# A change to a kernel

A Trainium2 kernel in raw Bass. Each change is traced through the code before it is run; then its result is given, and at the end why.

## The inputs

From the reference program:

~~~python
kernel_name = 'mk_vit_tower_d2_tok_img512_r4_03a5ab'
~~~

The reference program's inputs, by name, type and shape:

~~~text
x: float32 [64, 3, 224, 224]
L0_tok_W_main: float32 [64, 768]
L0_tok_b_main: float32 [64]
L0_tok_W_sx: float32 [16, 768]
L0_tok_b_sx: float32 [16]
L0_tok_W_sy: float32 [16, 768]
L0_tok_b_sy: float32 [16]
L0_tok_ln_g: float32 [128]
L0_tok_ln_b: float32 [128]
L0_attn_A: float32 [128]
L0_attn_B: float32 [128, 128]
L0_attn_C: float32 [128, 128]
L0_attn_D: float32 [128, 128]
L0_attn_Wg: float32 [128, 128]
L0_attn_bias_h: float32 [128]
L0_attn_bias_y: float32 [128]
L0_ffn_W: float32 [7, 160, 160]
L0_ffn_b: float32 [7, 160]
L1_attn_W_ih: float32 [256, 128]
L1_attn_W_hh: float32 [256, 256]
L1_attn_b_ih: float32 [256]
L1_attn_b_hh: float32 [256]
L1_attn_W_out: float32 [128, 256]
L1_attn_b_out: float32 [128]
L1_ffn_W1: float32 [8, 128, 256]
L1_ffn_b1: float32 [8, 256]
L1_ffn_W2: float32 [8, 256, 128]
L1_ffn_b2: float32 [8, 128]
L1_ffn_Wg: float32 [128, 8]
L1_ffn_bg: float32 [8]
~~~

## The kernel

This version passes the check below. Parts that the changes do not touch are left out, as marked.

~~~python
from contextlib import ExitStack
import concourse.bass as bass
import numpy as np
from concourse import mybir
F32 = mybir.dt.float32
BF16 = mybir.dt.bfloat16
U32 = mybir.dt.uint32
I32 = mybir.dt.int32
ALU = mybir.AluOpType
ACT = mybir.ActivationFunctionType
AX = mybir.AxisListType
P = 128
B, SIDE, PATCH = 64, 14, 16
ROW = B * SIDE
HALF = ROW // 2
TILES = ROW // P
KC = 3 * PATCH * PATCH // P
PADDED = B * (SIDE + 1)
GROUP = 4
NE = 8
TOKENS = SIDE * ROW
TS = 256
MT = TS // P
CAP = TOKENS + TS
NTILES = (TOKENS + NE * (TS - 1)) // TS
WIDE = 2 * P + 4
WEXP = 4 * P + 4
NBUF = 8
NFIN = 4
NOWHERE = 60000.0
EPS = 1e-5
HSCALE = float(P) ** -0.5
SPANS = ((0, 4), (4, TILES))
V_TOKB, V_A, V_BH, V_BY, V_BO, NVEC = range(6)
LOOP = (2, 8)
LINKS = 38
POOL_LINKS = 10
PLAN = [
    ["e", "o0"],
    ["finish_tok", "gates0", "o1"],
    ["open0", "gates1"],
    ["open1", "h4", "xp1"],
    ["scan", "d", "project0a"],
    ["h4_add", "project0b", "xp2"],
    ["h4_stats", "y0", "y1"],
    ["h2", "tok_stats", "project0c"],
    ["h2_add", "n1", "z5n", "z5", "xp3"],
    ["h2_stats", "project1a"],
    ["logits"],
    ["pick", "h1_stats", "z3n", "project1b"],
    ["z3", "prefix", "project1c"],
    ["place", "z1n", "xp0"],
]
JOBS = {"e": (("e", 0), ("e", 1), 1), "gates0": (("sigmoid", 0), ("inputs", 0), 1),
        "gates1": (("sigmoid", 1), ("inputs", 1), 1), "o0": (("o", 0), -1), "o1": (("o", 1), -1),
# ... lines 56 to 59 left out
PER_ROW = {"e": 2, "sigmoid": 2, "inputs": 2, "o": 2, "h4": 2, "y": 2, "h2": 2, "d": 2, "z5": 2,
           "logits": 1, "z3": 2, "prefix": 1, "project0": 1, "project1": 1}
GENERAL = 4
class Row:
    def __init__(self, base, off):
        self.base, self.off, self.par = base, off, off % 2
    def valid(self):
        return not isinstance(self.base, int) or 0 <= self.base + self.off < SIDE
    def shift(self, by):
        return Row(self.base, self.off + by)
    def first(self):
        return isinstance(self.base, int) and self.base + self.off == 0
    def early(self):
        return isinstance(self.base, int) and self.base + self.off < 2
    def index(self):
        return self.base + self.off
    def count(self, per_row, n):
        return self.base * per_row + (self.off * per_row + n)
    def pair_count(self, per_row):
        if isinstance(self.base, int):
            return per_row * ((self.base + self.off) // 2 + 1)
        return self.base * (per_row // 2) + per_row * (self.off // 2 + 1)
def bank_turns():
    turns = []
    for name in (name for group in PLAN for name in group if name in JOBS):
        *jobs, off = JOBS[name]
        turns += [(kind, number, off) for kind, number in jobs]
    return turns
def bank_of(kind, job):
    return [t[:2] for t in TURNS].index((kind, job)) % GENERAL
TURNS = bank_turns()
def build(nc, x, w_tok, w_attn, vectors, rows_gb, w_ih, w_hh, w_out, b_rnn, w_gate, b_gate,
          ident, first_ids, triangle, experts, places, out):
    with ExitStack() as ctx:
        def sb(name, shape, dt=F32):
            return ctx.enter_context(nc.sbuf_tensor(name, shape, dt))
        def psum(name):
            return ctx.enter_context(nc.psum_tensor(name, [P, 512], F32))
        def sem(name):
            return ctx.enter_context(nc.semaphore(name))
# ... lines 100 to 103 left out
        a_minus_1 = sb("a_minus_1", [P, 1])
# ... lines 105 to 120 left out
        free = sb("free", [P, NE])
# ... lines 122 to 127 left out
        sh = [sb(f"sh{i}", [P, PADDED]) for i in range(2)]
        tok = [sb(f"tok{i}", [P, ROW]) for i in range(2)]
        tokT = sb("tokT", [P, TILES, P])
        h1 = sb("h1", [P, TILES, P])
        z1 = sb("z1", [P, TILES, P])
        z1f = sb("z1f", [P, ROW])
        gate = sb("gate", [P, ROW])
        inp = sb("inp", [P, ROW])
        first_term = sb("first_term", [P, B])
        hs = [sb(f"hs{i}", [P, ROW]) for i in range(2)]
        ys = sb("ys", [P, ROW])
        h2 = sb("h2", [P, TILES, P])
        h3 = [sb(f"h3_{i}", [P, TILES, P]) for i in range(2)]
        z3 = sb("z3", [P, TILES, P])
        z3f = sb("z3f", [P, ROW])
        hr = [sb(f"hr{i}", [P, SIDE, 2, B]) for i in range(2)]
        hparts = [sb(f"hparts{i}", [P, 3, 2, B], BF16) for i in range(2)]
        rest = sb("rest", [P, 2, B])
# ... lines 146 to 152 left out
        place = sb("place", [P, TILES, NE])
# ... lines 154 to 161 left out
        tilef = {n: sb("tilef_" + n, [1, NTILES]) for n in ("place", "expert", "any")}
        tileu = {n: sb("tileu_" + n, [1, NTILES], U32) for n in ("place", "expert")}
        freeu = sb("freeu", [1, NE], U32)
# ... lines 165 to 168 left out
        after = NBUF * MT * WIDE
        fin = [flat[0][:, after + i * TS:after + (i + 1) * TS].rearrange("p (m f) -> p m f", f=P)
               for i in range(NFIN)]
        after = NBUF * WEXP
# ... lines 173 to 181 left out
        scale = {k: sb("scale_" + k, [P, TILES]) for k in ("tok", "h1", "h2", "h4", "h3")}
# ... lines 183 to 187 left out
        bank = [psum(f"bank{i}") for i in range(GENERAL)]
        pbank = [psum(f"pbank{i}") for i in range(2)]
        rbank = [psum(f"rbank{i}") for i in range(2)]
# ... lines 191 to 196 left out
        did = {p: sem("did_" + p) for p in PER_ROW}
        left = {p: sem("left_" + p) for p in PER_ROW}
        tok_done = sem("tok_done")
        stepped = sem("stepped")
        state_done = sem("state_done")
        part_done = [sem(f"part_done{i}") for i in range(3)]
        split_done = sem("split_done")
        bparts_in = sem("bparts_in")
        xp_done = sem("xp_done")
        v = {n: sem("v_" + n) for n in ("logits", "place")}
        moments_done = {k: sem("moments_" + k) for k in ("tok", "h1", "h2", "h4")}
        scaled = {k: sem("scaled_" + k) for k in ("tok", "h1", "h2", "h4")}
        affine = sem("affine")
        n1_done, z1_done, z3_done, h3_done, z5_done = (
            sem(n + "_done") for n in ("n1", "z1", "z3", "h3", "z5"))
        scattered = [sem("scattered0"), sem("scattered1")]
        tables_done, pads_in = sem("tables_done"), sem("pads_in")
        tile_in = [sem(f"tile_in{i}") for i in range(NBUF)]
        t_z, t_zt, t_h, t_hid, t_hid1, t_y, t_yt, t_o, t_fin = (
            sem("t_" + n) for n in ("z", "zt", "h", "hid", "hid1", "y", "yt", "o", "fin"))
# ... lines 217 to 223 left out
        def wv(i):
            return vec[:, i:i + 1]
        def slot(eng, s, piece, before_step):
            for j, group in enumerate(PLAN):
                if s.valid():
                    before_step(s, j)
                for name in group:
                    piece(s, name)
        def all_slots(eng, piece, step, before=lambda: None, steady=lambda: None):
            for n in range(-4, LOOP[0] + 1):
                slot(eng, Row(0, n), piece, step)
            before()
            with eng.Fori(LOOP[0], LOOP[1] - 1, 2) as base:
                for n in range(2):
                    slot(eng, Row(base, n + 1), piece, step)
                steady()
            for n in range(LOOP[1] + 1, SIDE + 1):
                slot(eng, Row(0, n), piece, step)
        def write_pads(eng, some):
            eng.wait_ge(tables_done, 1)
            for i in range(2):
                eng.wait_ge(scattered[i], 16 * TILES * SIDE // 2)
            for e in some:
                at = eng.value_load(freeu[0:1, e:e + 1], min_val=0, max_val=NE * CAP - TS)
                eng.dma_start(places[bass.ds(at, TS), :].rearrange("(p m) f -> p m f", m=MT),
                              pad[:]).then_inc(pads_in, 16)
        block = ctx.enter_context(nc.Block())
        @block.sync
        def _(sp):
            sp.dma_start(wtok[:], w_tok).then_inc(wtok_in, 16)
            sp.dma_start(xs[0][:], x[0]).then_inc(x_in[0], 16)
            for dst, src in [(wattn, w_attn), (vec, vectors), (gb, rows_gb), (wih, w_ih),
                             (whh, w_hh), (wout, w_out), (brow, b_rnn), (wgate, w_gate),
                             (bgate, b_gate), (eye, ident), (ids, first_ids), (tri32, triangle)]:
                sp.dma_start(dst[:], src).then_inc(weights_in, 16)
            sp.dma_start(xs[1][:], x[1]).then_inc(x_in[1], 16)
            sp.wait_ge(split_done, 1)
# ... lines 261 to 263 left out
            def piece(s, name):
# ... lines 265 to 269 left out
                if name == "finish_tok":
                    f, nxt = s.shift(2), s.shift(3)
                    if f.valid():
# ... lines 273 to 277 left out
                        s_in = shifts_in[f.par]
                        sp.dma_start(dst[64:80, 0:PADDED - 1], mine[80:96, 2:]).then_inc(s_in, 16)
                        sp.dma_start(dst[80:96, :], mine[64:80, 0:PADDED]).then_inc(s_in, 16)
                        below = yp[nxt.par][112:128, 1:] if nxt.valid() else zeros[0:16, :]
                        sp.dma_start(dst[96:112, :], below).then_inc(s_in, 16)
                        if nxt.valid():
                            if not f.first():
                                sp.wait_ge(tok_done, f.count(1, 0))
                            sp.dma_start(sh[nxt.par][112:128, :], mine[96:112, 1:])\
                                .then_inc(shifts_in[nxt.par], 16)
            all_slots(sp, piece, lambda s, j: None)
            write_pads(sp, range(0, NE, 2))
            sp.wait_ge(pads_in, 16 * NE)
            def load(t, i, first):
                if not first:
                    sp.wait_ge(t_fin, t - NBUF + 1)
                at = sp.value_load(tileu["place"][0:1, bass.ds(t, 1)], min_val=0,
                                   max_val=NE * CAP - TS)
                sp.dma_start(rows[i][:], places[bass.ds(at, TS), :].rearrange(
                    "(p m) f -> p m f", m=MT)).then_inc(tile_in[i], 16)
                e = sp.value_load(tileu["expert"][0:1, bass.ds(t, 1)], min_val=0, max_val=NE - 1)
                sp.dma_start(wexp[i][:], experts[bass.ds(e, 1), :, :].rearrange(
                    "e p w -> (e p) w")).then_inc(tile_in[i], 16)
# ... lines 301 to 306 left out
        def _(pe):
            pe.wait_ge(wtok_in, 16)
            def claim(s, name, job):
                t = [turn[:2] for turn in TURNS].index((name, job))
                before = [(s, b) for b in range(t - GENERAL, -1, -GENERAL)]
                before += [(s.shift(-1), b) for b in reversed(range(len(TURNS)))
                           if b % GENERAL == t % GENERAL]
                for at, b in before:
                    p, j, off = TURNS[b]
                    if at.shift(off).valid():
                        pe.wait_ge(left[p], at.shift(off).count(PER_ROW[p], j + 1))
                        break
                return bank[t % GENERAL]
            def transposes(s, r, name, src):
                for c, (a, b) in enumerate(SPANS):
                    dst = claim(s, name, c)
                    for m in range(a, b):
                        ins = pe.transpose(dst[:, (m - a) * P:(m - a + 1) * P], src(m), eye[:])
                    ins.then_inc(did[name], 1)
            def piece(s, name):
# ... lines 327 to 359 left out
                if name in ("y0", "y1") and u.valid():
# ... lines 361 to 366 left out
                    pe.matmul(dst[:, 0:HALF], wattn[:, 2, :],
                              hs[u.par][:, c * HALF:(c + 1) * HALF],
                              start=False, stop=True).then_inc(did["y"], 1)
                if name == "h2" and u.valid():
                    pe.wait_ge(left["y"], u.count(2, 2))
                    transposes(s, u, "h2", lambda m: ys[:, m * P:(m + 1) * P])
                if name == "z3" and u.valid():
                    pe.wait_ge(z3_done, u.count(1, 1))
                    transposes(s, u, "z3", lambda m: z3[:, m, :])
                if name in ("o0", "o1") and w.valid():
                    c = int(name[1])
                    pe.wait_ge(state_done, w.count(SIDE, SIDE))
                    dst = claim(s, "o", c)
                    for k in range(2):
                        states = hr[w.par][:, :, k, c * B // 2:(c + 1) * B // 2]\
                            .rearrange("p j b -> p b j")
                        ins = pe.matmul(dst[:, 0:HALF], wout[:, k, :], states,
                                        start=(k == 0), stop=(k == 1))
                    ins.then_inc(did["o"], 1)
                if name == "h4" and w.valid():
                    pe.wait_ge(left["o"], w.count(2, 2))
                    transposes(s, w, "h4", lambda m: os_[:, m * P:(m + 1) * P])
                if name == "z5" and w.valid():
# ... lines 390 to 399 left out
                if name == "prefix" and w.valid():
# ... lines 401 to 408 left out
                    for m in range(TILES):
                        ins = pe.matmul(dst[:, wide:wide + NE], ones[:],
                                        onehotb[:, m * NE:(m + 1) * NE],
                                        start=False, stop=(m == TILES - 1), skip_group_check=True)
                    ins.then_inc(did[name], 1)
            def inputs_of_group(r, g):
                if not r.valid():
                    return
                j = g * GROUP
                n = min(GROUP, SIDE - j)
                if g == 0:
                    pe.wait_ge(left["z3"], r.count(2, 2))
                last = r.count(SIDE, j - GROUP) if g else r.count(SIDE, -(SIDE % GROUP))
                if g or not r.first():
                    if not (r.first() and g == 1):
                        pe.wait_ge(state_done, last)
                inputs = z3f[:].rearrange("p (b j) -> p j b", j=SIDE)[:, j:j + n, :]
                at = rbank[g % 2][:].rearrange("p (j m b) -> p j m b", m=2, b=B)
                for m in range(2):
                    pe.matmul(at[:, 0:n, m, :], wih[:, m, :], inputs,
                              start=(m == 0), stop=False, skip_group_check=True)
                for m in range(2):
                    ins = pe.matmul(at[:, 0:n, m, :], bparts[:, m * P:(m + 1) * P],
                                    ones3[:, 0:n * B].rearrange("p (j b) -> p j b", b=B),
                                    start=False, stop=True, skip_group_check=True)
                ins.then_inc(xp_done, 1)
            def step(s, j):
                if s.first() and j == 0:
                    return
                base = (j % GROUP) * 2 * B
                for part in range(3):
                    pe.wait_ge(part_done[part], s.count(SIDE, j))
                    for m in range(2):
                        for k in range(2):
                            for other in range(3 - part):
                                ins = pe.matmul(
                                    rbank[j // GROUP % 2][:, base + m * B:base + (m + 1) * B],
                                    whhp[other][:, k, m, :],
                                    hparts[(j + 1) % 2][:, part, k, :],
                                    start=False, stop=True, skip_group_check=True)
                ins.then_inc(stepped, 1)
            all_slots(pe, piece, step)
            def turn(t, i, z, mid, y):
# ... lines 452 to 495 left out
        def _(act):
            act.wait_ge(weights_in, 16 * 12)
            act.wait_ge(zeroed, 1)
            def leave(r, name, job, dst, src, func=ACT.Identity, **kw):
                act.wait_ge(did[name], r.count(PER_ROW[name], job + 1))
                nc.scalar.activation(dst, src, func, **kw).then_inc(left[name], 1)
            def turn_bank(name, job):
                return bank[bank_of(name, job)]
            def leave_transposes(r, name, dst):
                for c, (a, b) in enumerate(SPANS):
                    leave(r, name, c, dst(a, b), turn_bank(name, c)[:, 0:(b - a) * P])
            def normalise(dst, src, key):
                for m in range(TILES):
                    ins = nc.scalar.activation(dst[:, m, 0:P], src[:, m, :], ACT.Identity,
                                               bias=shift[key][:, m:m + 1],
                                               scale=scale[key][:, m:m + 1])
                return ins
            def piece(s, name):
# ... lines 514 to 537 left out
                    c = int(name[1])
                    leave(u, "y", c, ys[:, c * HALF:(c + 1) * HALF],
                          turn_bank("y", c)[:, 0:HALF], bias=byscaled[:, 0:1], scale=HSCALE)
                if name == "n1" and d.valid():
                    if not d.first():
                        act.wait_ge(left["h2"], d.count(2, 0))
                    act.wait_ge(scaled["tok"], d.count(1, 1))
                    normalise(h1, tokT, "tok").then_inc(n1_done, 1)
                if name == "z1n" and d.valid():
                    act.wait_ge(scaled["h1"], d.count(1, 1))
                    if not d.first():
                        act.wait_ge(did["e"], d.count(2, 0))
                    normalise(z1, h1, "h1").then_inc(z1_done, 1)
                if name == "z3n" and u.valid():
                    act.wait_ge(scaled["h2"], u.count(1, 1))
                    if not u.first():
                        act.wait_ge(did["z3"], u.count(2, 0))
                    normalise(z3, h2, "h3").then_inc(z3_done, 1)
                    if not u.early():
                        act.wait_ge(left["h4"], u.count(2, -2))
                    normalise(h3[u.par], h2, "h2").then_inc(h3_done, 1)
                if name == "z5n" and w.valid():
                    act.wait_ge(scaled["h4"], w.count(1, 1))
                    mine = zh[w.par]
                    normalise(mine, mine[:, :, P:2 * P], "h4").then_inc(z5_done, 1)
                if name == "z3" and u.valid():
                    if not u.first():
                        act.wait_ge(xp_done, u.count(4, 0))
                    leave_transposes(u, "z3", lambda a, b: z3f[:, a * P:b * P])
                if name in ("o0", "o1") and w.valid():
# ... lines 568 to 574 left out
            def tile_z(t, n, first):
                act.wait_ge(t_z, t + 1)
                if not first:
                    act.wait_ge(t_h, 2 * (t - 1))
                nc.scalar.activation(zt[n % 2][:], bank[n % 2][:, 0:TS], ACT.Identity)\
                    .then_inc(t_zt, 1)
            def tile_rest(t, i, first):
                act.wait_ge(t_h, 2 * t + 1)
                if not first:
                    act.wait_ge(t_y, t - 1)
                nc.scalar.activation(hid[i % 2][:, 0, :], pbank[0][:, 0:TS], ACT.Relu,
                                     bias=wexp[i][:, 4 * P:4 * P + 1]).then_inc(t_hid, 1)
                act.wait_ge(t_y, t + 1)
                if not first:
                    act.wait_ge(t_o, t - 1)
                nc.scalar.activation(yt[i % 2][:], bank[2 + i % 2][:, 0:TS], ACT.Identity,
                                     bias=wexp[i][:, 4 * P + 2:4 * P + 3]).then_inc(t_yt, 1)
# ... lines 592 to 604 left out
        def _(pool):
            links = [0]
            def link(ins, s):
                links[0] += 1
                ins.then_inc(pool_chain, 1)
                if isinstance(s.base, int):
                    pool.wait_ge(pool_chain, links[0])
                else:
                    pool.wait_ge(pool_chain, (s.base - LOOP[0]) * POOL_LINKS + links[0])
            links_before = [0]
            def steady():
                turns = (LOOP[1] - LOOP[0]) // 2
                assert links[0] - links_before[0] == 2 * POOL_LINKS, links[0] - links_before[0]
                links[0] += (turns - 1) * 2 * POOL_LINKS
            pool.wait_ge(weights_in, 16 * 12)
            pool.wait_ge(consts_done, 1)
            def carry(cell=0, count=carried):
                nc.gpsimd.tensor_tensor(carrier[:, cell:cell + 1], carrier[:, 2:3],
                                        carrier[:, 2:3], ALU.add).then_inc(count, 1)
            def small(dst, a, b, op):
                return nc.gpsimd.tensor_tensor(dst[:], a[:], b[:], op)
            def scale_and_shift(s, r, key):
                pool.wait_ge(moments_done[key], r.count(1, 1))
                link(small(scale[key], veps[key], minus_half, ALU.pow), s)
                small(shift[key], minus_mean[key], scale[key], ALU.mult).then_inc(scaled[key], 1)
            def piece(s, name):
                u, w, d = s.shift(1), s.shift(-1), s.shift(2)
                if name == "tok_stats" and d.valid():
                    scale_and_shift(s, d, "tok")
                if name == "n1" and d.valid():
                    g = gb[:, 0, :].unsqueeze(1).broadcast_to([P, TILES, P])
                    b = gb[:, 1, :].unsqueeze(1).broadcast_to([P, TILES, P])
                    pool.wait_ge(n1_done, d.count(1, 1))
                    nc.gpsimd.tensor_tensor(h1[:], h1[:], g, ALU.mult).then_inc(affine, 1)
                    pool.wait_ge(affine, d.count(2, 1))
                    nc.gpsimd.tensor_tensor(h1[:], h1[:], b, ALU.add).then_inc(affine, 1)
                if name == "h1_stats" and d.valid():
                    scale_and_shift(s, d, "h1")
                if name == "h2_stats" and u.valid():
# ... lines 644 to 647 left out
                    link(nc.gpsimd.tensor_tensor(veps["h3"][:], veps["h3"][:], mv["h2"][:, :, 1],
                                                 ALU.mult), s)
# ... lines 650 to 667 left out
            def tile_out(t, i):
                pool.wait_ge(t_fin, t + 1)
                if not isinstance(t, int) or t:
                    pool.wait_ge(t_carried, t)
                carry(1, t_carried)
                for m in range(MT):
                    nc.gpsimd.indirect_dma_start(
                        out, bass.IndirectOffsetOnAxis(ap=fid[i % NFIN][:, m:m + 1], axis=0),
                        fin[i % NFIN][:, m, :], None, bounds_check=TOKENS - 1,
                        oob_is_err=False).then_inc(out_done[i % NFIN], 16)
# ... lines 678 to 685 left out
        def _(dve):
            links = [0]
            def link(ins, s=Row(0, 0)):
                links[0] += 1
                ins.then_inc(dve_chain, 1)
                if isinstance(s.base, int):
                    dve.wait_ge(dve_chain, links[0])
                else:
                    dve.wait_ge(dve_chain, (s.base - LOOP[0]) * LINKS + links[0])
# ... lines 695 to 729 left out
            def turn_bank(name, job):
                return bank[bank_of(name, job)]
            links_before = [0]
            def steady():
                turns = (LOOP[1] - LOOP[0]) // 2
                assert links[0] - links_before[0] == 2 * LINKS, links[0] - links_before[0]
                links[0] += (turns - 1) * 2 * LINKS
            def moments(s, key, src):
                for m in range(TILES):
                    ins = dve.bn_stats(stats[key][:, m, :], src[:, m, :])
                link(ins, s)
                dve.memset(scratch[:], 0.0).then_inc(scratched, 1)
                for m in range(TILES):
                    ins = dve.bn_aggr(mv[key][:, m, :], stats[key][:, m, :])
                link(ins, s)
                dve.tensor_scalar(minus_mean[key][:], mv[key][:, :, 0], -1.0, None, ALU.mult)
                dve.tensor_scalar(veps[key][:], mv[key][:, :, 1], EPS, None, ALU.add)\
                    .then_inc(moments_done[key], 1)
            def piece(s, name):
                u, w, d = s.shift(1), s.shift(-1), s.shift(2)
                if name == "finish_tok" and d.valid():
                    dve.wait_ge(shifts_in[d.par], d.pair_count(64))
                    dve.wait_ge(left["project1"], d.count(1, 1))
                    if not d.early():
                        dve.wait_ge(did["d"], d.count(2, -2))
                    own = yp[d.par][64:128, 1:].rearrange("p (b j) -> p b j", j=SIDE + 1)
                    other = sh[d.par][64:128, :].rearrange("p (b j) -> p b j", j=SIDE + 1)
                    dve.scalar_tensor_tensor(
                        tok[d.par][64:128, :].rearrange("p (b j) -> p b j", j=SIDE),
                        own[:, :, 0:SIDE], vec[64:128, 0:1], other[:, :, 0:SIDE],
                        ALU.add, ALU.add).then_inc(tok_done, 1)
                if name == "tok_stats" and d.valid():
                    dve.wait_ge(left["d"], d.count(2, 2))
                    moments(s, "tok", tokT)
                if name == "h1_stats" and d.valid():
                    dve.wait_ge(affine, d.count(2, 2))
                    moments(s, "h1", h1)
                if name in ("open0", "open1") and u.valid():
                    c = int(name[4])
                    cols = slice(c * HALF, (c + 1) * HALF)
                    dve.wait_ge(left["sigmoid"], u.count(2, c + 1))
                    link(dve.tensor_scalar(gate[:, cols], gate[:, cols], 0.05, 0.95,
                                           ALU.max, ALU.min), s)
                    dve.wait_ge(did["inputs"], u.count(2, c + 1))
                    dve.scalar_tensor_tensor(inp[:, cols], turn_bank("inputs", c)[:, 0:HALF],
                                             wv(V_BH), gate[:, cols], ALU.add, ALU.mult)\
                        .then_inc(left["inputs"], 1)
                if name == "scan" and u.valid():
                    dve.wait_ge(left["inputs"], u.count(2, 2))
                    link(dve.tensor_scalar(gate[:], gate[:], a_minus_1[:, 0:1], 1.0,
                                           ALU.mult, ALU.add), s)
                    a3 = gate[:].rearrange("p (b j) -> p b j", j=SIDE)
                    b3 = inp[:].rearrange("p (b j) -> p b j", j=SIDE)
                    if not u.first():
                        before = hs[1 - u.par][:].rearrange("p (b j) -> p b j", j=SIDE)
# ... lines 785 to 787 left out
                    link(dve.memset(a3[:, :, 0], 0.0), s)
                    if not u.early():
                        dve.wait_ge(did["y"], u.count(2, -2))
                    dve.tensor_tensor_scan(hs[u.par][:], gate[:], inp[:], 0.0, ALU.mult, ALU.add)\
                        .then_inc(scan_done, 1)
                    dve.wait_ge(scan_done, u.count(1, 1))
                if name == "h2_add" and u.valid():
                    if not u.first():
                        dve.wait_ge(h3_done, u.count(1, 0))
                    for c, (a, b) in enumerate(SPANS):
                        dve.wait_ge(did["h2"], u.count(2, c + 1))
                        dve.tensor_tensor(h2[:, a:b, :], h1[:, a:b, :],
                                          turn_bank("h2", c)[:, 0:(b - a) * P].rearrange(
                                              "p (m f) -> p m f", f=P), ALU.add)\
                            .then_inc(left["h2"], 1)
                if name == "h2_stats" and u.valid():
                    dve.wait_ge(left["h2"], u.count(2, 2))
                    moments(s, "h2", h2)
                if name == "h4_add" and w.valid():
                    mine = zh[w.par]
                    if not w.early():
                        dve.wait_ge(scattered[w.par], w.pair_count(16 * TILES) - 16 * TILES)
                    dve.wait_ge(h3_done, w.count(1, 1))
                    for c, (a, b) in enumerate(SPANS):
                        dve.wait_ge(did["h4"], w.count(2, c + 1))
# ... lines 813 to 841 left out
                if name == "place" and w.valid():
# ... lines 843 to 848 left out
                    dve.tensor_tensor(free[:], free[:], src[:, wide:wide + NE], ALU.add)\
                        .then_inc(left["prefix"], 1)
                    link(dve.tensor_tensor(place[:], place[:], onehot[:], ALU.mult), s)
                    link(dve.tensor_reduce(placef[:], place[:], AX.X, ALU.add), s)
                    if not w.early():
                        dve.wait_ge(scattered[w.par], w.pair_count(16 * TILES) - 16 * TILES)
                    dve.tensor_copy(placeu[w.par][:], placef[:]).then_inc(v["place"], 1)
                    dve.wait_ge(left["prefix"], w.count(1, 1))
            def step(s, j):
                if s.first() and j == 0:
                    dve.wait_ge(xp_done, 1)
                else:
                    dve.wait_ge(stepped, s.count(SIDE, j))
                if j == 0 and not s.early():
                    dve.wait_ge(did["o"], s.count(2, -2))
                base = (j % GROUP) * 2 * B
                state, parts = hr[s.par][:, j, :, :], hparts[j % 2]
                dve.tensor_scalar(state, rbank[j // GROUP % 2][:, base:base + 2 * B].rearrange(
                    "p (m b) -> p m b", b=B), 0.0, None, ALU.max).then_inc(state_done, 1)
                dve.wait_ge(state_done, s.count(SIDE, j + 1))
                dve.tensor_copy(parts[:, 0, :, :], state).then_inc(part_done[0], 1)
                dve.wait_ge(part_done[0], s.count(SIDE, j + 1))
                link(dve.tensor_tensor(rest[:], state, parts[:, 0, :, :], ALU.subtract), s)
                dve.tensor_copy(parts[:, 1, :, :], rest[:]).then_inc(part_done[1], 1)
                dve.wait_ge(part_done[1], s.count(SIDE, j + 1))
                dve.tensor_tensor(parts[:, 2, :, :], rest[:], parts[:, 1, :, :], ALU.subtract)\
                    .then_inc(part_done[2], 1)
            all_slots(dve, piece, step, lambda: links_before.append(links_before.pop() + links[0]),
                      steady)
            count, tiles, ends, starts, one = (row8[n][:] for n in (
                "count", "tiles", "ends", "starts", "one"))
            link(dve.tensor_tensor(count, free[0:1, :], region[0:1, :], ALU.subtract))
            link(dve.tensor_scalar(count, count, float(TS - 1), None, ALU.add))
            link(dve.tensor_copy(row8i[:], count))
            link(dve.tensor_single_scalar(row8i[:], row8i[:], TS.bit_length() - 1,
# ... lines 884 to 888 left out
            def over_tiles(a):
                return a.unsqueeze(1).broadcast_to(wide)
# ... lines 891 to 899 left out
            link(dve.tensor_reduce(tilef["place"][:], b[:], AX.X, ALU.add))
            link(dve.tensor_scalar(count, rank[0:1, :], -1.0, float(NE), ALU.mult, ALU.add))
            link(dve.tensor_tensor(b[:], a[:], over_tiles(count), ALU.mult))
            link(dve.tensor_reduce(tilef["expert"][:], b[:], AX.X, ALU.add))
            link(dve.tensor_scalar(tilef["any"][:], tilef["any"][:], -1.0, 1.0,
                                   ALU.mult, ALU.add))
            link(dve.scalar_tensor_tensor(tilef["place"][:], tilef["any"][:],
                                          free[0:1, NE - 1:NE], tilef["place"][:],
                                          ALU.mult, ALU.add))
            link(dve.tensor_copy(tileu["place"][:], tilef["place"][:]))
            link(dve.tensor_copy(tileu["expert"][:], tilef["expert"][:]))
            dve.tensor_copy(freeu[:], free[0:1, :]).then_inc(tables_done, 1)
            def tile_hidden(t, i, first):
                dve.wait_ge(t_h, 2 * t + 2)
                if not first:
                    dve.wait_ge(t_y, t - 1)
                dve.tensor_scalar(hid[i % 2][:, 1, :], pbank[1][:, 0:TS],
                                  wexp[i][:, 4 * P + 1:4 * P + 2], 0.0, ALU.add, ALU.max)\
                    .then_inc(t_hid1, 1)
            def tile_fin(t, i, first):
                n = i % NFIN
                if first:
                    dve.wait_ge(t_o, t + 1)
                else:
                    dve.wait_ge(out_done[n], first_use(t, n))
                    dve.wait_ge(t_o, t + 1)
                dve.tensor_copy(fid[n][:], rows[i][:, :, 2 * P]).then_inc(t_ids, 1)
                dve.wait_ge(t_ids, t + 1)
                dve.tensor_tensor(fin[n][:], rows[i][:, :, P:2 * P],
                                  rbank[i % 2][:, 0:TS].rearrange("p (m f) -> p m f", f=P),
                                  ALU.add).then_inc(t_fin, 1)
            def first_use(t, n):
                return (t - n) * (16 * MT // NFIN)
# ... lines 933 to 941 left out
def patch_rows(x):
    t = np.asarray(x).reshape(B, 3, SIDE, PATCH, SIDE, PATCH).transpose(2, 1, 3, 5, 0, 4)
    return np.ascontiguousarray(t.reshape(SIDE, KC, P, ROW).transpose(0, 2, 1, 3))
def patch_weights(w_main, w_sx, w_sy):
    d, ds, h = w_main.shape[0], w_sx.shape[0], PATCH // 2
    w = np.zeros((d + 4 * ds, 3, PATCH, PATCH), w_main.dtype)
    w[:d] = w_main.reshape(d, 3, PATCH, PATCH)
    sx, sy = (a.reshape(ds, 3, PATCH, PATCH) for a in (w_sx, w_sy))
    w[d:d + ds, :, :, h:] = sx[:, :, :, :h]
    w[d + ds:d + 2 * ds, :, :, :h] = sx[:, :, :, h:]
    w[d + 2 * ds:d + 3 * ds, :, h:, :] = sy[:, :, :h, :]
    w[d + 3 * ds:, :, :h, :] = sy[:, :, h:, :]
    return np.ascontiguousarray(w.reshape(-1, KC, P).transpose(2, 1, 0))
def kernel(**inputs):
# ... lines 956 to 959 left out
    tok, at, rn, ff = "L0_tok_", "L0_attn_", "L1_attn_", "L1_ffn_"
# ... lines 961 to 987 left out
    args = [nc.dram_tensor(f"in_{k}", t.shape, mybir.dt.from_np(t.dtype),
                           kind="ExternalInput").ap() for k, t in arrays.items()]
    places = nc.dram_tensor("places", (NE * CAP, WIDE), F32, kind="Internal").ap()
    out = nc.dram_tensor("out", (TOKENS, P), F32, kind="ExternalOutput").ap()
# ... lines 992 to 997 left out
~~~

## The check

Each version is built for the chip and then run in the instruction-level simulator with its race detector on. The run must end, and the outputs must be finite and agree with the reference within bounds. A version can fail by a data race, a semaphore race, a deadlock, NaN or inf, wrong values, a read of memory that it has not written, or a refusal by the build. The simulator fills memory that was never written with NaN and refuses most reads of bytes that still belong to an earlier tile.

## Change 1, to the kernel above

~~~diff
--- before.py
+++ after.py
@@ -33,23 +33,23 @@
 SPANS = ((0, 4), (4, TILES))
 V_TOKB, V_A, V_BH, V_BY, V_BO, NVEC = range(6)
 LOOP = (2, 8)
-LINKS = 38
+LINKS = 21
 POOL_LINKS = 10
 PLAN = [
     ["e", "o0"],
     ["finish_tok", "gates0", "o1"],
-    ["open0", "gates1"],
-    ["open1", "h4", "xp1"],
-    ["scan", "d", "project0a"],
-    ["h4_add", "project0b", "xp2"],
-    ["h4_stats", "y0", "y1"],
-    ["h2", "tok_stats", "project0c"],
-    ["h2_add", "n1", "z5n", "z5", "xp3"],
-    ["h2_stats", "project1a"],
-    ["logits"],
-    ["pick", "h1_stats", "z3n", "project1b"],
-    ["z3", "prefix", "project1c"],
-    ["place", "z1n", "xp0"],
+    ["open0", "gates1", "h4"],
+    ["open1", "h4_add", "keep0", "d", "xp1"],
+    ["scan", "project0a", "project0b"],
+    ["tok_stats", "y0", "y1"],
+    ["h4_stats", "h2", "xp2", "n1"],
+    ["h2_add", "keep1", "project0c"],
+    ["h2_stats", "z5n", "project1a", "xp3"],
+    ["h1_stats", "z5"],
+    ["logits", "project1b"],
+    ["pick", "keep2", "z3n", "project1c"],
+    ["z3", "prefix", "z1n"],
+    ["keep3", "place", "xp0", "h3n"],
 ]
 JOBS = {"e": (("e", 0), ("e", 1), 1), "gates0": (("sigmoid", 0), ("inputs", 0), 1),
         "gates1": (("sigmoid", 1), ("inputs", 1), 1), "o0": (("o", 0), -1), "o1": (("o", 1), -1),
@@ -128,11 +128,12 @@
         sh = [sb(f"sh{i}", [P, PADDED]) for i in range(2)]
         tok = [sb(f"tok{i}", [P, ROW]) for i in range(2)]
         tokT = sb("tokT", [P, TILES, P])
-        h1 = sb("h1", [P, TILES, P])
+        h1 = [sb(f"h1_{i}", [P, TILES, P]) for i in range(2)]
         z1 = sb("z1", [P, TILES, P])
         z1f = sb("z1f", [P, ROW])
         gate = sb("gate", [P, ROW])
         inp = sb("inp", [P, ROW])
+        decay = sb("decay", [P, ROW])
         first_term = sb("first_term", [P, B])
         hs = [sb(f"hs{i}", [P, ROW]) for i in range(2)]
         ys = sb("ys", [P, ROW])
@@ -198,8 +199,10 @@
         left = {p: sem("left_" + p) for p in PER_ROW}
         tok_done = sem("tok_done")
         stepped = sem("stepped")
-        state_done = sem("state_done")
         part_done = [sem(f"part_done{i}") for i in range(3)]
+        rest_done = sem("rest_done")
+        kept = sem("kept")
+        clipped, decayed = sem("clipped"), sem("decayed")
         split_done = sem("split_done")
         bparts_in = sem("bparts_in")
         xp_done = sem("xp_done")
@@ -210,7 +213,7 @@
         n1_done, z1_done, z3_done, h3_done, z5_done = (
             sem(n + "_done") for n in ("n1", "z1", "z3", "h3", "z5"))
         scattered = [sem("scattered0"), sem("scattered1")]
-        tables_done, pads_in = sem("tables_done"), sem("pads_in")
+        ends_known, tables_done, pads_in = sem("ends_known"), sem("tables_done"), sem("pads_in")
         tile_in = [sem(f"tile_in{i}") for i in range(NBUF)]
         t_z, t_zt, t_h, t_hid, t_hid1, t_y, t_yt, t_o, t_fin = (
             sem("t_" + n) for n in ("z", "zt", "h", "hid", "hid1", "y", "yt", "o", "fin"))
@@ -240,9 +243,7 @@
             for n in range(LOOP[1] + 1, SIDE + 1):
                 slot(eng, Row(0, n), piece, step)
         def write_pads(eng, some):
-            eng.wait_ge(tables_done, 1)
-            for i in range(2):
-                eng.wait_ge(scattered[i], 16 * TILES * SIDE // 2)
+            eng.wait_ge(ends_known, 1)
             for e in some:
                 at = eng.value_load(freeu[0:1, e:e + 1], min_val=0, max_val=NE * CAP - TS)
                 eng.dma_start(places[bass.ds(at, TS), :].rearrange("(p m) f -> p m f", m=MT),
@@ -288,6 +289,9 @@
             all_slots(sp, piece, lambda s, j: None)
             write_pads(sp, range(0, NE, 2))
             sp.wait_ge(pads_in, 16 * NE)
+            for i in range(2):
+                sp.wait_ge(scattered[i], 16 * TILES * SIDE // 2)
+            sp.wait_ge(tables_done, 1)
             def load(t, i, first):
                 if not first:
                     sp.wait_ge(t_fin, t - NBUF + 1)
@@ -375,7 +379,7 @@
                     transposes(s, u, "z3", lambda m: z3[:, m, :])
                 if name in ("o0", "o1") and w.valid():
                     c = int(name[1])
-                    pe.wait_ge(state_done, w.count(SIDE, SIDE))
+                    pe.wait_ge(kept, w.count(4, 4))
                     dst = claim(s, "o", c)
                     for k in range(2):
                         states = hr[w.par][:, :, k, c * B // 2:(c + 1) * B // 2]\
@@ -418,10 +422,8 @@
                 n = min(GROUP, SIDE - j)
                 if g == 0:
                     pe.wait_ge(left["z3"], r.count(2, 2))
-                last = r.count(SIDE, j - GROUP) if g else r.count(SIDE, -(SIDE % GROUP))
-                if g or not r.first():
-                    if not (r.first() and g == 1):
-                        pe.wait_ge(state_done, last)
+                if not r.first() or g >= 2:
+                    pe.wait_ge(kept, r.count(4, g - 1))
                 inputs = z3f[:].rearrange("p (b j) -> p j b", j=SIDE)[:, j:j + n, :]
                 at = rbank[g % 2][:].rearrange("p (j m b) -> p j m b", m=2, b=B)
                 for m in range(2):
@@ -538,21 +540,36 @@
                     c = int(name[1])
                     leave(u, "y", c, ys[:, c * HALF:(c + 1) * HALF],
                           turn_bank("y", c)[:, 0:HALF], bias=byscaled[:, 0:1], scale=HSCALE)
+                if name in ("open0", "open1") and u.valid():
+                    c = int(name[4])
+                    cols = slice(c * HALF, (c + 1) * HALF)
+                    act.wait_ge(clipped, u.count(2, c + 1))
+                    nc.scalar.activation(decay[:, cols], gate[:, cols], ACT.Identity, bias=1.0,
+                                         scale=a_minus_1[:, 0:1]).then_inc(decayed, 1)
+                if name.startswith("keep") and s.valid():
+                    g = int(name[4])
+                    n = min(GROUP, SIDE - g * GROUP)
+                    act.wait_ge(stepped, s.count(SIDE, g * GROUP + n - 1))
+                    if g == 0 and not s.early():
+                        act.wait_ge(did["o"], s.count(2, -2))
+                    nc.scalar.activation(
+                        hr[s.par][:, g * GROUP:g * GROUP + n, :, :],
+                        rbank[g % 2][:, 0:n * 2 * B].rearrange("p (j m b) -> p j m b", m=2, b=B),
+                        ACT.Relu).then_inc(kept, 1)
                 if name == "n1" and d.valid():
-                    if not d.first():
-                        act.wait_ge(left["h2"], d.count(2, 0))
                     act.wait_ge(scaled["tok"], d.count(1, 1))
-                    normalise(h1, tokT, "tok").then_inc(n1_done, 1)
+                    normalise(h1[d.par], tokT, "tok").then_inc(n1_done, 1)
                 if name == "z1n" and d.valid():
                     act.wait_ge(scaled["h1"], d.count(1, 1))
                     if not d.first():
                         act.wait_ge(did["e"], d.count(2, 0))
-                    normalise(z1, h1, "h1").then_inc(z1_done, 1)
+                    normalise(z1, h1[d.par], "h1").then_inc(z1_done, 1)
                 if name == "z3n" and u.valid():
                     act.wait_ge(scaled["h2"], u.count(1, 1))
                     if not u.first():
                         act.wait_ge(did["z3"], u.count(2, 0))
                     normalise(z3, h2, "h3").then_inc(z3_done, 1)
+                if name == "h3n" and u.valid():
                     if not u.early():
                         act.wait_ge(left["h4"], u.count(2, -2))
                     normalise(h3[u.par], h2, "h2").then_inc(h3_done, 1)
@@ -635,9 +652,10 @@
                     g = gb[:, 0, :].unsqueeze(1).broadcast_to([P, TILES, P])
                     b = gb[:, 1, :].unsqueeze(1).broadcast_to([P, TILES, P])
                     pool.wait_ge(n1_done, d.count(1, 1))
-                    nc.gpsimd.tensor_tensor(h1[:], h1[:], g, ALU.mult).then_inc(affine, 1)
+                    mine = h1[d.par][:]
+                    nc.gpsimd.tensor_tensor(mine, mine, g, ALU.mult).then_inc(affine, 1)
                     pool.wait_ge(affine, d.count(2, 1))
-                    nc.gpsimd.tensor_tensor(h1[:], h1[:], b, ALU.add).then_inc(affine, 1)
+                    nc.gpsimd.tensor_tensor(mine, mine, b, ALU.add).then_inc(affine, 1)
                 if name == "h1_stats" and d.valid():
                     scale_and_shift(s, d, "h1")
                 if name == "h2_stats" and u.valid():
@@ -763,22 +781,22 @@
                     moments(s, "tok", tokT)
                 if name == "h1_stats" and d.valid():
                     dve.wait_ge(affine, d.count(2, 2))
-                    moments(s, "h1", h1)
+                    moments(s, "h1", h1[d.par])
                 if name in ("open0", "open1") and u.valid():
                     c = int(name[4])
                     cols = slice(c * HALF, (c + 1) * HALF)
                     dve.wait_ge(left["sigmoid"], u.count(2, c + 1))
-                    link(dve.tensor_scalar(gate[:, cols], gate[:, cols], 0.05, 0.95,
-                                           ALU.max, ALU.min), s)
+                    dve.tensor_scalar(gate[:, cols], gate[:, cols], 0.05, 0.95, ALU.max, ALU.min)\
+                        .then_inc(clipped, 1)
+                    dve.wait_ge(clipped, u.count(2, c + 1))
                     dve.wait_ge(did["inputs"], u.count(2, c + 1))
                     dve.scalar_tensor_tensor(inp[:, cols], turn_bank("inputs", c)[:, 0:HALF],
                                              wv(V_BH), gate[:, cols], ALU.add, ALU.mult)\
                         .then_inc(left["inputs"], 1)
                 if name == "scan" and u.valid():
                     dve.wait_ge(left["inputs"], u.count(2, 2))
-                    link(dve.tensor_scalar(gate[:], gate[:], a_minus_1[:, 0:1], 1.0,
-                                           ALU.mult, ALU.add), s)
-                    a3 = gate[:].rearrange("p (b j) -> p b j", j=SIDE)
+                    dve.wait_ge(decayed, u.count(2, 2))
+                    a3 = decay[:].rearrange("p (b j) -> p b j", j=SIDE)
                     b3 = inp[:].rearrange("p (b j) -> p b j", j=SIDE)
                     if not u.first():
                         before = hs[1 - u.par][:].rearrange("p (b j) -> p b j", j=SIDE)
@@ -788,7 +806,7 @@
                     link(dve.memset(a3[:, :, 0], 0.0), s)
                     if not u.early():
                         dve.wait_ge(did["y"], u.count(2, -2))
-                    dve.tensor_tensor_scan(hs[u.par][:], gate[:], inp[:], 0.0, ALU.mult, ALU.add)\
+                    dve.tensor_tensor_scan(hs[u.par][:], decay[:], inp[:], 0.0, ALU.mult, ALU.add)\
                         .then_inc(scan_done, 1)
                     dve.wait_ge(scan_done, u.count(1, 1))
                 if name == "h2_add" and u.valid():
@@ -796,7 +814,7 @@
                         dve.wait_ge(h3_done, u.count(1, 0))
                     for c, (a, b) in enumerate(SPANS):
                         dve.wait_ge(did["h2"], u.count(2, c + 1))
-                        dve.tensor_tensor(h2[:, a:b, :], h1[:, a:b, :],
+                        dve.tensor_tensor(h2[:, a:b, :], h1[u.par][:, a:b, :],
                                           turn_bank("h2", c)[:, 0:(b - a) * P].rearrange(
                                               "p (m f) -> p m f", f=P), ALU.add)\
                             .then_inc(left["h2"], 1)
@@ -859,24 +877,26 @@
                     dve.wait_ge(xp_done, 1)
                 else:
                     dve.wait_ge(stepped, s.count(SIDE, j))
-                if j == 0 and not s.early():
-                    dve.wait_ge(did["o"], s.count(2, -2))
                 base = (j % GROUP) * 2 * B
-                state, parts = hr[s.par][:, j, :, :], hparts[j % 2]
-                dve.tensor_scalar(state, rbank[j // GROUP % 2][:, base:base + 2 * B].rearrange(
-                    "p (m b) -> p m b", b=B), 0.0, None, ALU.max).then_inc(state_done, 1)
-                dve.wait_ge(state_done, s.count(SIDE, j + 1))
-                dve.tensor_copy(parts[:, 0, :, :], state).then_inc(part_done[0], 1)
+                sums = rbank[j // GROUP % 2][:, base:base + 2 * B].rearrange(
+                    "p (m b) -> p m b", b=B)
+                parts = hparts[j % 2]
+                dve.tensor_scalar(parts[:, 0, :, :], sums, 0.0, None, ALU.max)\
+                    .then_inc(part_done[0], 1)
                 dve.wait_ge(part_done[0], s.count(SIDE, j + 1))
-                link(dve.tensor_tensor(rest[:], state, parts[:, 0, :, :], ALU.subtract), s)
-                dve.tensor_copy(parts[:, 1, :, :], rest[:]).then_inc(part_done[1], 1)
+                dve.scalar_tensor_tensor(parts[:, 1, :, :], sums, 0.0, parts[:, 0, :, :],
+                                         ALU.max, ALU.subtract).then_inc(part_done[1], 1)
+                dve.scalar_tensor_tensor(rest[:], sums, 0.0, parts[:, 0, :, :],
+                                         ALU.max, ALU.subtract).then_inc(rest_done, 1)
                 dve.wait_ge(part_done[1], s.count(SIDE, j + 1))
+                dve.wait_ge(rest_done, s.count(SIDE, j + 1))
                 dve.tensor_tensor(parts[:, 2, :, :], rest[:], parts[:, 1, :, :], ALU.subtract)\
                     .then_inc(part_done[2], 1)
             all_slots(dve, piece, step, lambda: links_before.append(links_before.pop() + links[0]),
                       steady)
             count, tiles, ends, starts, one = (row8[n][:] for n in (
                 "count", "tiles", "ends", "starts", "one"))
+            dve.tensor_copy(freeu[:], free[0:1, :]).then_inc(ends_known, 1)
             link(dve.tensor_tensor(count, free[0:1, :], region[0:1, :], ALU.subtract))
             link(dve.tensor_scalar(count, count, float(TS - 1), None, ALU.add))
             link(dve.tensor_copy(row8i[:], count))
@@ -907,8 +927,7 @@
                                           free[0:1, NE - 1:NE], tilef["place"][:],
                                           ALU.mult, ALU.add))
             link(dve.tensor_copy(tileu["place"][:], tilef["place"][:]))
-            link(dve.tensor_copy(tileu["expert"][:], tilef["expert"][:]))
-            dve.tensor_copy(freeu[:], free[0:1, :]).then_inc(tables_done, 1)
+            dve.tensor_copy(tileu["expert"][:], tilef["expert"][:]).then_inc(tables_done, 1)
             def tile_hidden(t, i, first):
                 dve.wait_ge(t_h, 2 * t + 2)
                 if not first:
~~~

### Trace

1. The hunks in order.
- LINKS goes from 38 to 21. PLAN is regrouped, adding keep0..3 and h3n.
- `h1` becomes two buffers and `decay` is new.
- `state_done` goes. `rest_done`, `kept`, `clipped`, `decayed` and `ends_known` arrive.
- `write_pads` waits only on `ends_known`. SP takes the `scattered` and `tables_done` waits before its loads.
- On PE, `o` and `inputs_of_group` wait on `kept`.
- ACT computes `decay`, copies rbank to `hr` by Relu, indexes `h1` by parity, drops the `left["h2"]` wait, and splits h3n from z3n.
- Pool and DVE index `h1` by parity, and the DVE scan uses `decay`.
- The DVE step reads PSUM three times and writes no state.
- `freeu` is copied earlier, and `tables_done` moves to the expert copy.

2. Link count. Removed per slot: 14 from `rest`, 2 from the clips, 1 from the gate transform. 38 - 17 = 21, which equals LINKS. Pool's links are untouched at 10.

3. Does the new PLAN change bank turns? The order stays e, e, o0, sigmoid0, inputs0, o1, sigmoid1, inputs1, h4 twice, d twice, y twice, h2 twice, z5 twice, logits, z3 twice, prefix. The indices are the same, so `bank_of` is unchanged. Some JOBS lines are left out.

4. Do the claims stall?
- h4 chunk 0 (index 8, bank 0) needs inputs0 left. DVE open0 does that in group 2 after step 2, and PE issued step 2 before h4.
- d chunk 1 (index 11, bank 3) needs inputs1. DVE open1 in group 3 needs only PE step 3, which precedes d.
- y0 (bank 0) needs h4 chunk 0 left. `h4_add` is in group 3 and y0 in group 5.
- h2 (bank 2) needs d, left by ACT in group 3. z5 in group 9 needs z5n in group 8, which needs Pool h4_stats in group 6.
- logits needs the h2 add of group 7. z3 in group 12 follows z3n in group 11.
- h1_stats in group 9 needs affine from group 6. No cycle appears in printed lines.

5. The recurrence. `stepped` after step (s,j) is 14s+j, since row 0 step 0 returns early.
- keep0 waits 14s+3 in group 3, keep1 waits 14s+7 in group 7, keep2 waits 14s+11 in group 11, keep3 waits 14s+13 in group 13. Each matches its PE step. In row 0 the values are 3, 7, 11, 13. In row 13 the last is 195, and PE reaches it.
- xp2 into rbank[0] waits kept >= 4r+1 (keep0). xp3 into rbank[1] waits 4r+2 (keep1). Next row's xp0 waits 4r-1 (keep2 of the row before), and xp1 waits 4r (keep3). Row 0 skips g=0 and g=1, whose banks are fresh.

6. PE no longer waits for DVE's rbank reads through `state_done`. Is one overtaken? xp2 follows PE step 6, which waited for part_done[2] of step 5. That increment comes after DVE waited on `rest_done`, so the reads for j<=3 have ended. xp3 follows step 8, xp0 follows step 13, and xp1 follows the next row's step 3. All are covered.

7. The step's arithmetic and operands. High is bf16(max(sum,0)); middle is bf16(max(sum,0)-high); `rest` is the same difference in fp32; low is rest-middle. This is the old split. Each `scalar_tensor_tensor` has one PSUM tensor and one SBUF tensor, within the one-PSUM-input limit in the Trainium skill's PSUM page. Reads of parts 0, 1 and `rest` each follow a wait. `hparts[j%2]` was last read by PE step j-1, and DVE waits stepped 14s+j. `rest` is rewritten only after PE consumed part 2.

8. `hr`. keep0 waits did["o"] >= 2(s-1), so row s-2's reads of the same parity are over. `o` waits kept >= 4w+4, all four keeps. The Relu shapes are [P,4,2,64], and [P,2,2,64] for g=3.

9. Do ACT and DVE meet in rbank? keep0 and DVE step 3 both become ready at stepped 14s+3, and both read rbank[0], all partitions. keep0 covers columns 0..511 and the step 384..511. For keep0 ACT's `clipped` wait in open1 of the same group puts DVE step 3 first in rows 0 to 12; in row 13, which has no open1, nothing orders the two reads. keep1, keep2 and keep3 are paired with steps 7, 11 and 13, and nothing orders those reads in any row. The Trainium skill's PSUM page says ScalarE reading against VectorE reading in one bank and quadrant collides on silicon. The bytes are not changed by either party, so this is no conflict of a write with a read; whether the check's PSUM bank conflict includes two reads is not settled by printed lines. This stays open as the main risk.

10. `h1` with n1's wait dropped. n1 of row d overwrites row d-2's buffer. Its last foreign reader is DVE h2_add of row d-2 in the previous slot, group 7. DVE then waited left["h2"] in h2_stats before tok_stats of row d, whose moments lead through Pool to scaled["tok"], which ACT awaits. z1n of row d-2 is ACT's own read, and ACT has since awaited did["e"] of that row, which PE raises after its `z1_done` wait. Pool and both DVE reads use the matching parity.

11. `decay`. DVE clips then increments `clipped`; ACT waits 2u+c+1, reads gate and writes decay; DVE waits decayed 2u+2 before the first-column work. Row u+1's write waits on clips that DVE issues after its scan_done wait, so the previous scan is finished. `a_minus_1` was used by DVE before; its writer is left out, but precedes `clipped` on DVE's queue if it stays there. Identity with bias 1.0 and a [P,1] scale gives 1+gate*(a-1), as before. Gate is next overwritten by ACT only after it awaits the next row's did["sigmoid"]; PE had by then awaited scan_done, and DVE had awaited `decayed` before that scan.

12. h3n moved to group 13. h2_add of row u+1 waits h3_done u+1, so h2 survives. Scale and shift for h2 are rewritten by Pool only after that row's moments. left["h4"] >= 2(u-1) is met by h4_add in group 3 of this slot. h4_add of row s-1 needs h3n from slot s-2. No stall.

13. Earlier statistics. Pool's h4_stats precedes n1 in group 6, so in the slots that have both, DVE's affine wait in group 9 covers Pool's reads of the h4 moments before the next row's. Pool rewrites scale tok only after its own n1_done wait for the row before.

14. Pads. `freeu` is copied after DVE waited left["prefix"] for row 13, so `free` is final. Scattered rows lie below free[e] and pads occupy free[e]..free[e]+255, inside a region of CAP = TOKENS+256 if regions are spaced by CAP. The bytes are disjoint from scatters in flight. Reads on SP follow pads_in 128, both `scattered` totals and tables_done, so places and the tables are complete. A detector taking an indirect scatter as the whole tensor would object; pad DMAs from two engines at register addresses were already unordered, which speaks for real addresses there.

15. Space grows by two buffers of 896*4 = 3584 B, 7 KiB. The whole total cannot be formed because declarations are left out.

16. Weighing. No counter mismatch, stale read or cycle was found. The riskiest new access is keepN reading rbank: against PE the `kept` and `stepped` waits close it, while against DVE it is a pair of unordered reads. Second is the pad write beside scatters, closed by disjoint addresses. The forecast is a pass, with a race report as the main alternative.

Verdict before the run: it passes the check (chance of passing: 69 in 100).

### Result

The version failed with a data race.

~~~text
PsumBankConflict: PSUM bank conflict (core 0): PE WRITE(rbank0) and the earlier DVE READ(rbank0) both use PSUM bank 6, partitions 0-31, and nothing orders them: the earlier instruction is DVE instruction #201 and engine PE is only synchronized with DVE instructions through #199.
Prior Instruction I-8946 : DVE TensorScalarPtr out=[dt.float32@rest_set:[[128, 128], [1, 128]]] in=[dt.float32@rbank0_set:[[512, 128], [1, 128]], 0, dt.bfloat16@hparts0_set:[[384, 128], [1, 128]]] op0=AluOpType.max reverse0=False op1=AluOpType.subtract reverse1=False apply_transpose=False is_tensor_scalar_addr=False is_scalar_tensor_tensor=True is_tensor_tensor_scan=False negate_second_output=False  update:S[rest_done]++1
Current Instruction I-913 :  PE Matmult wait:S[part_done0]>=1 out=[dt.float32@rbank0_set+128:[[512, 128], [1, 64]]] in=[dt.bfloat16@hparts0_set:[[384, 128], [1, 64]], dt.bfloat16@whhp0_set:[[512, 128], [1, 128]]] start_tensor_calc=False stop_tensor_calc=True tile_size=(128, 128) tile_position=(0, 0) 
~~~

## Trying a fix

In the message, DVE #201 is the `rest` read of `rbank[0]` that increments `rest_done`. PE's matmul into columns 128..191 belongs to step 1 and has waited only for `part_done0` >= 1, which covers DVE through #199, the high part. #200 (middle) and #201 still read PSUM. The change made these two read `sums`; formerly they read SBUF copies. Trace step 6 checks the `xp` matmuls but not the recurrence step in the same bank. PE must await the last read, `rest_done` at 14s+j, before its first matmul; the DVE queue puts #200 earlier. Waiting only at part 1 would be too late. The `keep` reads on ACT likewise meet DVE's reads of the group's last step, a silicon collision per the Trainium skill's PSUM page, so they need `rest_done` as well.

~~~diff
--- before.py
+++ after.py
@@ -439,4 +439,5 @@
                     return
                 base = (j % GROUP) * 2 * B
+                pe.wait_ge(rest_done, s.count(SIDE, j))
                 for part in range(3):
                     pe.wait_ge(part_done[part], s.count(SIDE, j))
@@ -551,4 +552,5 @@
                     n = min(GROUP, SIDE - g * GROUP)
                     act.wait_ge(stepped, s.count(SIDE, g * GROUP + n - 1))
+                    act.wait_ge(rest_done, s.count(SIDE, g * GROUP + n))
                     if g == 0 and not s.early():
                         act.wait_ge(did["o"], s.count(2, -2))
~~~

PE's first matmul of each step now follows all three PSUM reads of the step before. ACT waits for 14s+4, 14s+8, 14s+12 and 14s+14, counts that DVE reaches before its pieces of the same group, so no cycle appears in printed lines. No link or buffer is added. The remaining risk is a second fault hidden by the first: the pad writes beside scatters, the regrouped plan, or left-out lines. A pass is favoured. Chance of passing: 77 in 100.

The patched version passed the check.

The run confirms that the two waits together pass; it was not run on a chip. The fault is cured: the PE wait puts DVE's reads before the next step's writes. The ACT wait was not tested alone, so whether the check reports two reads stays open. Given up is the overlap of the part 0 and part 1 matmuls with DVE's later reads of the step before; within one bank that overlap was the fault. At j = 0, 4, 8 and 12, where the bank changes, the printed lines suggest that the PE wait could be left out; that was not run.

## Why change 1 failed

The conflict goes by bank and quadrant, so disjoint columns do not help. The earlier kernel read the bank once, into `state`, and waited for `state_done` before the copy that raised `part_done[0]`; that one increment therefore released the bank too. The Trainium skill's PSUM page agrees with the check: a TensorE write meeting a VectorE read there raises `PSUM_COLLISION` and can corrupt the read. A chip would be harmed when they overlap; that was not run.

The trace in hindsight. Step 6 asked the right question, whether PE overtakes DVE's reads, but concluded "All are covered." after testing xp0 to xp3. Step 1 had noted that the DVE step reads PSUM three times, yet step 7 checked ordering only for `hparts` and `rest`. Step 16 named the keeps as the riskiest access. That the `kept` and `stepped` waits close them against PE holds, but the recurrence's own writes against DVE's reads were not weighed, and the forecast of a pass was wrong.

Step 9 left unordered ACT and DVE reads of one bank open. The PSUM page includes reads against reads, so that was a second chip hazard; whether the check reports such a pair is not shown. In the patched version each keep waits for `rest_done` of its last step, and DVE's next step in that bank needs inputs that PE writes after `kept`. The patch does not touch step 14's early pads, and the run passed with them.

To carry over. When one staged copy out of PSUM becomes several direct reads, check that the increment releasing the next matmul into that bank and the quadrants read follows the last read, even when the columns are disjoint. Include the recurrence's own matmuls, not only those that refill the bank.
